# A change to a kernel

A Trainium2 kernel in raw Bass. Each change is traced through the code before it is run; then its result is given, and at the end why.

## The inputs

From the reference program:

~~~python
kernel_name = 'mk_seq_preln_d2_jaxref_r8_4b84d8'
~~~

The reference program's inputs, by name, type and shape:

~~~text
L0_attn_in_features: float32 [16, 256, 128]
L0_attn_Wq: float32 [128, 128]
L0_attn_Wk: float32 [128, 128]
L0_attn_Wv: float32 [128, 128]
L0_attn_Wo: float32 [128, 128]
L0_ffn_router_w: float32 [128, 8]
L0_ffn_router_b: float32 [8]
L0_ffn_w1: float32 [8, 128, 512]
L0_ffn_b1: float32 [8, 512]
L0_ffn_w2: float32 [8, 512, 128]
L0_ffn_b2: float32 [8, 128]
L1_attn_wq: float32 [64, 128]
L1_attn_wk: float32 [64, 128]
L1_attn_wv: float32 [64, 128]
L1_attn_wo: float32 [128, 64]
L1_ffn_w_gate: float32 [128, 8]
L1_ffn_b_gate: float32 [8]
L1_ffn_W1: float32 [8, 128, 512]
L1_ffn_b1: float32 [8, 512]
L1_ffn_W2: float32 [8, 512, 128]
L1_ffn_b2: float32 [8, 128]
~~~

## The kernel

This version passes the check below. Parts that the changes do not touch are left out, as marked.

~~~python
import concourse.bass as bass
from concourse import mybir
from concourse.alu_op_type import AluOpType as ALU
from contextlib import ExitStack
F32 = mybir.dt.float32
BF16 = mybir.dt.bfloat16
I32 = mybir.dt.int32
ACT = mybir.ActivationFunctionType
AX = mybir.AxisListType
P = 128
NSEQ, S, D = 16, 256, 128
TPS = S // P
NT = NSEQ * TPS
# ... lines 14 to 17 left out
E = 8
# ... lines 19 to 30 left out
def norm_scales(nc, t, n, start=0):
    with ExitStack() as ctx:
        step, var_ready, std_ready = t["norm_step"], t["norm_var_ready"], t["norm_std_ready"]
        block = ctx.enter_context(nc.Block(no_gpsimd_drain=True))
        stats, mean, rstd, tmp = t["stats"][:, start:NT, :], t["mean"][:, start:NT], t["rstd"][:, start:NT], t["ntmp"][:, :, start:NT]
        me, m2e, mo, m2o = stats[:, :, 1], stats[:, :, 2], stats[:, :, 4], stats[:, :, 5]
        @block.vector
        def _(dve):
            nc.vector.tensor_tensor(mean, me, mo, ALU.add)
            nc.vector.tensor_tensor(tmp[:, 0, :], me, mo, ALU.subtract)
            nc.vector.tensor_tensor(tmp[:, 1, :], m2e, m2o, ALU.add).then_inc(step, 1)
# ... lines 42 to 46 left out
            nc.vector.scalar_tensor_tensor(out=tmp[:, 3, :], in0=tmp[:, 1, :], scalar=1.0 / D, in1=tmp[:, 2, :],
                                           op0=ALU.mult, op1=ALU.add).then_inc(var_ready, 1)
# ... lines 49 to 57 left out
def scatter_rows(nc, t, scattered, k, i):
    nc.gpsimd.indirect_dma_start(out=t["queue0"], out_offset=bass.IndirectOffsetOnAxis(ap=t["rseats"][:, k, i:i + 1], axis=0),
                                 in_=t["rxr"][:, i, k, :], in_offset=None).then_inc(scattered, 16)
def causal_attention(nc, t, dram, scratch):
    NU = 12
    NB = 4
# ... lines 64 to 67 left out
    with ExitStack() as ctx:
        def sb(name, shape, dt):
            return ctx.enter_context(nc.sbuf_tensor(name, shape, dt))
        def sem(name):
            return ctx.enter_context(nc.semaphore(name))
        xn = sb("xn", [P, TPS, D], F32)
        xnT = [sb(f"xnT{i}", [D, S], F32) for i in range(NB)]
# ... lines 75 to 89 left out
        rxr, rseats, top, filled, cst = t["rxr"], t["rseats"], t["top"], t["filled"], t["cst"]
# ... lines 91 to 94 left out
        ident, identb = t["ident"], t["identb"]
# ... lines 96 to 111 left out
        o_done, rcp_ready, on_ready = sem("o_done"), sem("rcp_ready"), sem("on_ready")
        onT_done, onT_ready, out_done, x_added = sem("onT_done"), sem("onT_ready"), sem("out_done"), sem("x_added")
# ... lines 114 to 118 left out
        stats, ntmp = t["stats"], t["ntmp"]
# ... lines 120 to 151 left out
        def run(eng, body, prologue, tail):
            prologue()
            for b in range(NSEQ):
                body(b, b % NB, s1=b + LEAD < NSEQ, s2=b + 1 < NSEQ, s4=b > 0)
            tail(NSEQ - 1, (NSEQ - 1) % NB)
        @block.tensor
        def _(pe):
            def transpose_x(c, r, normed):
# ... lines 160 to 167 left out
                for s in range(TPS):
                    last = nc.tensor.transpose(mix_ps[:, bank_of(c), s * P:(s + 1) * P], xn[:, s, :], ident[:])
                last.then_inc(xnT_done, 1)
            def turn_rows(b, g, h, pair):
# ... lines 172 to 178 left out
                if bank == 1:
                    pe.wait_ge(resid_ready, min(b + LEAD, NSEQ))
                for k in range(2):
                    last = nc.tensor.transpose(mix_ps[:, bank, S + k * P:S + (k + 1) * P], rxr[:, i + k, 0, 0:D], ident[:])
# ... lines 183 to 194 left out
            def rank(g):
# ... lines 196 to 198 left out
                nc.tensor.matmul(out.rearrange("p j e -> p (j e)"), t["before"][:], rpick[:, 0:J + 1, :].rearrange("p j e -> p (j e)"),
                                 start=True, stop=False, skip_group_check=True)
                for j in range(J):
                    last = nc.tensor.matmul(out[:, j + 1:J + 1, :], t["onesb"][:],
                                            rpick[:, j:j + 1, :].to_broadcast([P, J - j, E]), start=False, stop=(j == J - 1),
                                            skip_group_check=True)
                last.then_inc(r_ranked, 1)
            def project_qk(c, r):
# ... lines 207 to 212 left out
                nc.tensor.matmul(mix_ps[:, bank_of(c), 0:S], t["wq0"][:], xnT[r][:], start=True, stop=True)
                nc.tensor.matmul(mix_ps[:, bank_of(c), S:2 * S], t["wk0"][:], xnT[r][:], start=True, stop=True).then_inc(qk_done, 1)
            def project_v(c, r, normed, projected):
# ... lines 216 to 223 left out
                for s in range(TPS):
                    last = nc.tensor.matmul(mix_ps[:, v_bank(c), s * P:(s + 1) * P], xnT[r][:, s * P:(s + 1) * P],
                                            t["wv0"][:], start=True, stop=True)
                last.then_inc(v_done, 1)
            def unit(c, r, k):
# ... lines 229 to 237 left out
                nc.tensor.matmul(bank[:, :, keys - P:keys], identb[:], t["mask_qk"][:, 0:n, :],
                                 start=True, stop=False, skip_group_check=True)
                for j in range(n):
                    last = nc.tensor.matmul(bank[:, j, :], qst[r][0:KS, h0 + j, s * P:(s + 1) * P],
                                            kst[r][0:KS, h0 + j, 0:keys], start=False, stop=True, skip_group_check=True)
# ... lines 243 to 269 left out
            def values(c, r, u):
# ... lines 271 to 276 left out
                for j in range(4):
                    nc.tensor.matmul(av_ps[32 * j:32 * j + 32, col:col + S], vaug[r % 2][:, 0, head_of(u, j), :], pT[u][:, j * S:(j + 1) * S],
                                     start=(u % 2 == 0), stop=False, tile_position=(0, 32 * j), skip_group_check=True)
                for j in range(4):
                    last = nc.tensor.matmul(av_ps[32 * j:32 * j + 32, col + P:col + S], vaug[r % 2][:, 1, head_of(u, j), :],
                                            pT[u][:, 4 * S + j * P:4 * S + (j + 1) * P], start=False, stop=(u % 2 == 1),
                                            tile_position=(0, 32 * j), skip_group_check=True)
                last.then_inc(av_done, 1)
            def transpose_o(c, r):
                pe.wait_ge(oT_ready, c + 1)
                if counts(c):
                    pe.wait_ge(x_added, c)
                pe.wait_ge(v_ready, t_v(c) * 2)
                for s in range(TPS):
                    for u in range(NQ // 2):
                        last = nc.tensor.transpose(mix_ps[:, s, u * P:(u + 1) * P], oT[r % 2][:, u, s * P:(s + 1) * P], ident[:])
                last.then_inc(o_done, 1)
            def t_v(c):
                return c + 2 if not isinstance(c, int) else min(c + 2, NSEQ)
            def transpose_on(c):
                pe.wait_ge(on_ready, 2 * (c + 1))
                for s in range(TPS):
                    last = nc.tensor.transpose(mix_ps[:, 0, s * P:(s + 1) * P], on[:, s, :], ident[:])
# ... lines 300 to 320 left out
            def body(b, r, s1=True, s2=True, s4=True):
                before, after, later = (r - 1) % NB, (r + 1) % NB, (r + LEAD) % NB
                projected = b + LEAD + 1 if s1 else NSEQ
# ... lines 324 to 380 left out
        def _(act):
            def copy_xT(c, r):
# ... lines 383 to 387 left out
                nc.scalar.copy(xnT[r][:], mix_ps[:, bank_of(c), 0:S]).then_inc(xnT_ready, 1)
            def first_part(c, r):
# ... lines 390 to 392 left out
                nc.scalar.copy(parts[r % 2][:, :, 0, :], mix_ps[:, bank_of(c), :].rearrange("p (w s) -> p w s", w=2)).then_inc(part1_ready, 1)
            def copy_mT(c, r):
# ... lines 395 to 397 left out
                nc.scalar.copy(mT[:], max_ps[:, 0, :].bitcast(BF16)[0:NPART * H, 0:S]).then_inc(mT_ready, 1)
# ... lines 399 to 404 left out
            def take_oT(c, r):
                act.wait_ge(av_done, NQ * (c + 1))
                nc.scalar.copy(oT[r % 2][:].rearrange("p u s -> p (u s)"), av_ps[:]).then_inc(oT_ready, 1)
            def copy_onT(c):
# ... lines 409 to 411 left out
                nc.scalar.copy(onT[:], mix_ps[:, 0, 0:S]).then_inc(onT_ready, 1)
# ... lines 413 to 417 left out
            def take_rows(g, h, pair):
# ... lines 419 to 425 left out
                nc.scalar.copy(rxrT[h][:, 2 * pair * P:(2 * pair + 2) * P], mix_ps[:, 1 - pair, S:2 * S]).then_inc(r_xrT_ready, 1)
            def second_rows(g, h):
                first, n = half(g, h)
                act.wait_ge(r_xr_ready, first + n)
                nc.scalar.copy(rxr[:, first:first + n, 1, 0:D], rxr[:, first:first + n, 0, 0:D]).then_inc(r_both_ready, 1)
            def take_v(c, r):
# ... lines 432 to 435 left out
                for i in range(2):
                    nc.scalar.copy(pairs[:, :, i, (DH + 1) * i:(DH + 1) * i + DH],
# ... lines 438 to 497 left out
        def _(dve):
            def token_stats(first, end, closes):
                for i in range(first, end):
                    last = nc.vector.bn_stats(stats[:, i, :], x[:, i, :])
                if closes:
                    last.then_inc(scaling, 1)
            def scales(n, first, end):
                ts = slice(first, end)
                me, m2e, mo, m2o = stats[:, ts, 1], stats[:, ts, 2], stats[:, ts, 4], stats[:, ts, 5]
                dve.wait_ge(scaling, 4 * n - 3)
                nc.vector.tensor_tensor(mean[:, ts], me, mo, ALU.add)
                nc.vector.tensor_tensor(ntmp[:, 0, ts], me, mo, ALU.subtract)
                nc.vector.tensor_tensor(ntmp[:, 1, ts], m2e, m2o, ALU.add).then_inc(scaling, 1)
# ... lines 511 to 515 left out
                nc.vector.scalar_tensor_tensor(out=ntmp[:, 3, ts], in0=ntmp[:, 1, ts], scalar=1.0 / D, in1=ntmp[:, 2, ts],
                                               op0=ALU.mult, op1=ALU.add).then_inc(var_ready, 1)
# ... lines 518 to 558 left out
            def normalise_o(c):
                dve.wait_ge(o_done, c + 1)
# ... lines 561 to 571 left out
            def add_x(c):
                dve.wait_ge(out_done, c + 1)
                xs = x[:, bass.ds(c * TPS, TPS), :].rearrange("p s d -> p (s d)")
                nc.vector.tensor_tensor(xs, mix_ps[:, 0, S:2 * S], xs, ALU.add).then_inc(x_added, 1)
                dve.wait_ge(x_added, c + 1)
                for s in range(TPS):
                    last = nc.vector.bn_stats(t["stats"][:, bass.ds(c * TPS + s, 1), :], x[:, bass.ds(c * TPS + s, 1), :])
                last.then_inc(stats_done, 1)
            done = [0]
            def link(ins):
                done[0] += 1
                ins.then_inc(r_step, 1)
                dve.wait_ge(r_step, done[0])
            def route_scales(g):
                first, n = ROUTED[g]
                ts = slice(first, first + n)
                me, m2e, mo, m2o = stats[:, ts, 1], stats[:, ts, 2], stats[:, ts, 4], stats[:, ts, 5]
                dve.wait_ge(stats_done, (first + n) // TPS)
                dve.wait_ge(xn_ready, (first + n) // TPS)
                nc.vector.tensor_tensor(mean[:, ts], me, mo, ALU.add)
                nc.vector.tensor_tensor(ntmp[:, 0, ts], me, mo, ALU.subtract)
                link(nc.vector.tensor_tensor(ntmp[:, 1, ts], m2e, m2o, ALU.add))
# ... lines 594 to 596 left out
                nc.vector.scalar_tensor_tensor(out=ntmp[:, 3, ts], in0=ntmp[:, 1, ts], scalar=1.0 / D, in1=ntmp[:, 2, ts],
                                               op0=ALU.mult, op1=ALU.add).then_inc(r_var_ready, 1)
# ... lines 599 to 602 left out
            def route_rows(g, lo, hi):
                first, n = ROUTED[g]
                for i in range(first + lo, first + min(hi, n)):
                    nc.vector.tensor_scalar(rxr[:, i, 0, 0:D], x[:, i, :], mean[:, i:i + 1], rstd[:, i:i + 1],
# ... lines 607 to 609 left out
            def take_logits(g, h):
                first, n = half(g, h)
                dve.wait_ge(r_lg_done, 2 * g + h + 1)
                nc.vector.tensor_tensor(rlg[:, 4 * h:4 * h + n, :], mix_ps[:, 0, 0:n * E].rearrange("p (t e) -> p t e", e=E),
                                        t["br0"][:].unsqueeze(1).to_broadcast([P, n, E]), ALU.add).then_inc(r_lg_read, 1)
# ... lines 615 to 629 left out
            def second_top(g):
                first, n = ROUTED[g]
                link(nc.vector.scalar_tensor_tensor(out=rl2[:, 0:n, :], in0=rpick[:, 0:n, :], scalar=MASKED, in1=rlg[:, 0:n, :],
                                                    op0=ALU.mult, op1=ALU.add))
# ... lines 634 to 640 left out
            def take_ranks(g):
# ... lines 642 to 644 left out
                link(nc.vector.tensor_tensor(rplace[:, 0:J, :], ranks[:, 0:J, :], filled[:].unsqueeze(1).to_broadcast([P, J, E]), ALU.add))
                nc.vector.tensor_tensor(filled[:], ranks[:, J, :], filled[:], ALU.add).then_inc(r_rank_read, 1)
# ... lines 647 to 654 left out
            def prologue():
# ... lines 656 to 678 left out
                nc.vector.tensor_copy(t["before"][:], t["tri"][:, 0:P])
                nc.vector.tensor_copy(t["onesb"][:], t["tri"][:, P:2 * P])
                nc.vector.tensor_copy(rxr[:, :, :, D:D + 1].bitcast(I32).rearrange("p t k a -> p t (k a)"), t["ids"][:])
# ... lines 682 to 687 left out
            def body(b, r, s1=True, s2=True, s4=True):
# ... lines 689 to 736 left out
                if s4:
                    add_x(b - 1)
            def tail(b, r):
                seat(len(ROUTED) - 1)
                normalise_o(b)
                add_x(b)
            run(dve, body, prologue, tail)
        @block.gpsimd
        def _(pool):
# ... lines 746 to 749 left out
            def drop_future(c, u):
                pool.wait_ge(probs_ready, c * NQ + u + 1)
                nc.gpsimd.tensor_tensor(turn[:, u:u + 1], t["eps"][:], t["eps"][:], ALU.add)
# ... lines 753 to 767 left out
            def prologue():
                nc.gpsimd.memset(ones_row[:], 1.0).then_inc(ones_ready, 1)
                nc.gpsimd.memset(ident[:], 0.0).then_inc(blank, 1)
# ... lines 771 to 773 left out
                for name in ("ident", "identb"):
# ... lines 775 to 856 left out
def tables(nc, dve, t, slots, b, link, counted):
    NTL = n_tiles(slots)
    cst, filled, tidx, pads = t["cst"], t["filled"], t["tidx"], t["pads"]
    tcmp, tl, ends, past, here, ef, first, row, left, padf = b
# ... lines 861 to 870 left out
    link(nc.vector.tensor_tensor_scan(ends[:], t["tri"][:, P:P + E], tl[:], 0.0, ALU.mult, ALU.add))
# ... lines 872 to 882 left out
    link(nc.vector.scalar_tensor_tensor(out=row[:], in0=ef[:], scalar=float(REGION), in1=row[:], op0=ALU.mult, op1=ALU.add))
# ... lines 884 to 897 left out
def route(nc, t, slots, w, dram, start, GT, NG):
# ... lines 899 to 903 left out
    with ExitStack() as ctx:
# ... lines 905 to 908 left out
        def sem(name):
            return ctx.enter_context(nc.semaphore(name))
        xr = [t["rxr"][:, start + i * GT:start + (i + 1) * GT, :, :] for i in range(NG)]
# ... lines 912 to 936 left out
        def _(dve):
            done = [0]
            def link(ins):
                done[0] += 1
                ins.then_inc(step, 1)
                dve.wait_ge(step, done[0])
# ... lines 943 to 954 left out
            def choose(g):
                ts, at = slice(g * GT, (g + 1) * GT), slice(start + g * GT, start + (g + 1) * GT)
                dve.wait_ge(lg_done, g + 1)
                ins = nc.vector.tensor_tensor(lg[:, ts, :], lg_ps[g % 2][:], t[f"br{w}"][:].unsqueeze(1).to_broadcast([P, GT, E]), ALU.add)
# ... lines 959 to 963 left out
                if slots == 2:
                    link(last)
                    link(nc.vector.scalar_tensor_tensor(out=l2[:], in0=pick[:, 0:GT, :], scalar=MASKED, in1=lg[:, ts, :],
                                                        op0=ALU.mult, op1=ALU.add))
                    last = pick_first(l2[:], top[:, 1, at], 1)
                last.then_inc(picked, 1)
            def seat(g):
                ts = slice(start + g * GT, start + (g + 1) * GT)
                dve.wait_ge(ranked, g + 1)
                link(nc.vector.tensor_tensor(place[:], rank_ps[:, 0:J, :], filled[:].unsqueeze(1).to_broadcast([P, J, E]), ALU.add))
                link(nc.vector.tensor_tensor(place[:], place[:], pick[:, 0:J, :], ALU.mult))
                nc.vector.tensor_tensor(filled[:], rank_ps[:, J, :], filled[:], ALU.add).then_inc(rank_read, 1)
# ... lines 976 to 995 left out
            if slots == 2:
                link(nc.vector.tensor_scalar(gtmp[:, 2, :], gtmp[:, 1, :], 1.0, None, ALU.add))
# ... lines 998 to 1003 left out
        def _(act):
            for g in range(NG):
                for h in range(2):
# ... lines 1007 to 1010 left out
                    nc.scalar.copy(xrT[h][:, 0:rows], xT_ps[h][:, 0:rows]).then_inc(xT_ready, 1)
                if slots == 2:
                    act.wait_ge(xr_ready, GT * (g + 1))
                    nc.scalar.copy(xr[g][:, :, 1, 0:D], xr[g][:, :, 0, 0:D]).then_inc(both_ready, 1)
# ... lines 1015 to 1021 left out
        def _(pe):
            def logits(g):
                for h in range(2):
# ... lines 1025 to 1028 left out
                    for k in range(cuts[h + 1] - cuts[h]):
                        last = nc.tensor.transpose(xT_ps[h][:, k * P:(k + 1) * P], xr[g][:, cuts[h] + k, 0, 0:D], t["ident"][:])
# ... lines 1031 to 1039 left out
            def rank(g):
# ... lines 1041 to 1044 left out
                nc.tensor.matmul(rank_ps[:].rearrange("p j e -> p (j e)"), t["before"][:], pick[:].rearrange("p j e -> p (j e)"),
                                 start=True, stop=False, skip_group_check=True)
                for j in range(J):
                    last = nc.tensor.matmul(rank_ps[:, j + 1:J + 1, :], t["onesb"][:],
                                            pick[:, j:j + 1, :].to_broadcast([P, J - j, E]), start=False, stop=(j == J - 1),
                                            skip_group_check=True)
# ... lines 1051 to 1070 left out
def experts(nc, t, slots, w, ys):
    W = (w + 1) * (D + 1)
    NI, pads, tidx, queue = n_tiles(slots) // 2, t["pads"], t["tidx"], t[f"queue{w}"]
    ident, wpack = t["ident"], t[f"wpack{w}"]
    with ExitStack() as ctx:
# ... lines 1076 to 1079 left out
        def sem(name):
            return ctx.enter_context(nc.semaphore(name))
        xt, xT, hT, yt = sb("xt", [P, 2, W], 4), sb("xT", [P, 2 * RT]), sb("hT", [P, 2, FC, RT]), t["yt"]
# ... lines 1083 to 1146 left out
        def _(dve):
# ... lines 1148 to 1161 left out
            def take_y(i, r):
# ... lines 1163 to 1166 left out
                ins = nc.vector.tensor_tensor(yt[par][:], y_ps[par][:, 0:2 * RT].rearrange("p (s d) -> p s d", d=D), wb[r][:, :, PK:PK + D],
                                              ALU.add)
                if not w:
                    ins.then_inc(y_ready, 1)
                else:
                    ins.then_inc(biased, 1)
                    dve.wait_ge(biased, i + 1)
                    for s in range(2):
                        last = nc.vector.scalar_tensor_tensor(out=yt[par][:, s, :], in0=yt[par][:, s, :], scalar=xt[r][:, s, W - 1:W],
                                                              in1=xt[r][:, s, D + 1:W - 1], op0=ALU.mult, op1=ALU.add)
# ... lines 1177 to 1189 left out
        def _(act):
            def take_xT(i, par):
# ... lines 1192 to 1194 left out
                nc.scalar.copy(xT[par][:], xT_ps[:, 0:2 * RT]).then_inc(xT_ready, 1)
# ... lines 1196 to 1214 left out
        def _(pe):
            def transpose_in(i, r):
# ... lines 1217 to 1219 left out
                for s in range(2):
                    last = nc.tensor.transpose(xT_ps[:, s * P:(s + 1) * P], xt[r][:, s, 0:D], ident[:])
# ... lines 1222 to 1230 left out
                        last = nc.tensor.matmul(h_ps[par][:, s, c * RT:(c + 1) * RT], wb[r][:, s, c * P:(c + 1) * P],
                                                xT[par][:, s * RT:(s + 1) * RT], start=True, stop=True)
                    last.then_inc(h_done, 1)
            def second(i, r):
                par = r % 2
                if counts(i - 1):
                    pe.wait_ge(y_ready, i - 1)
                for s in range(2):
                    pe.wait_ge(hT_ready, i * 2 + s + 1)
                    for c in range(FC):
                        last = nc.tensor.matmul(y_ps[par][:, s * D:(s + 1) * D], hT[par][:, s, c, :],
                                                wb[r][:, s, FF + FC + c * D:FF + FC + (c + 1) * D], start=(c == 0), stop=(c == FC - 1))
                last.then_inc(y_done, 1)
            transpose_in(0, 0)
            def body(i, r):
                first = isinstance(i, int) and i == 0
                if first:
                    hidden(i, r)
                if has(i + 1):
                    transpose_in(i + 1, (r + 1) % 4)
                if has(i) and not first:
                    hidden(i, r)
                if has(i - 1):
                    second(i - 1, (r - 1) % 4)
            run(pe, body)
def wait_results(sp, t, slots, w):
    for par in range(2):
        sp.wait_ge(t[f"y_stored{w}"][par], 16 * (n_tiles(slots) // 2))
DL = 64
SCALED = ((0, 2), (2, 4), (6, 4), (10, 3), (13, 3))
LATER = ((0, 8), (8, 8), (16, 8), (24, 4), (28, 4))
PIECES = ((0, 2), (2, 2), (4, 4), (8, 4), (12, 4), (16, 4), (20, 4), (24, 8))
def bridge(nc, t, dram, ys):
    AHEAD, WEIGHED, LAG, LAST = 6, 9, 3, 4
    W = D + E
    x, mean, rstd, stats, ntmp, ident = t["x"], t["mean"], t["rstd"], t["stats"], t["ntmp"], t["ident"]
    gates, top, filled, cst = t["gates"], t["top"], t["filled"], t["cst"]
    rxr, rseats, scattered, loaded = t["rxr"], t["rseats"], t["scattered"], t["loaded"]
    ys_v = ys.rearrange("(k t p) d -> k p t d", k=2, p=P)
    o = E + NTHR + n_tiles(2)
    region = cst[:, o:o + E]
    with ExitStack() as ctx:
        def sb(name, shape, dt=F32):
            return ctx.enter_context(nc.sbuf_tensor(f"{name}_1", shape, dt))
        def ps(name):
            return ctx.enter_context(nc.psum_tensor(f"{name}_1", [P, 512], F32))
        def sem(name):
            return ctx.enter_context(nc.semaphore(f"{name}_1"))
        back = sb("back", [P, 2, NT, D])
        AT, B, BT, centre, wrc = sb("AT", [D, D]), sb("B", [D, W]), sb("BT", [D, D]), sb("centre", [D, D]), sb("wrc", [D, E])
        xn = [sb(f"xn{i}", [P, TPS, D]) for i in range(2)]
        xnT = [sb(f"xnT{i}", [D, S]) for i in range(2)]
        g_sb, t1 = [sb(f"g{i}", [D, D]) for i in range(2)], [sb(f"t1{i}", [D, D]) for i in range(2)]
        m_sb = [sb(f"m{i}", [D, W + E]) for i in range(2)]
        shift, turn = sb("shift", [P, NT]), sb("turn", [P, 2 * len(LATER)])
        terms, lg, gexp, gsum = sb("terms", [P, NT, 2 * E]), sb("lg", [P, NT, E]), sb("gexp", [P, 8, E]), sb("gsum", [P, 8])
        cand, cmax = sb("cand", [P, 8, E]), sb("cmax", [P, 8])
        pick, place, posf = sb("pick", [P, 9, E], BF16), sb("place", [P, 8, E]), sb("posf", [P, 8])
        bufs = table_buffers(sb, 1)
        x_ps, g_ps, t1_ps, m_ps, rank_ps = (ps(n) for n in ("x_ps", "g_ps", "t1_ps", "m_ps", "rank_ps"))
        o_ps = [ps(f"o_ps{i}") for i in range(2)]
        weighed, added, combined, step = sem("weighed"), sem("added"), sem("combined"), sem("step")
# ... lines 1293 to 1299 stand in the diff
        closes = {n + k - 1 - AHEAD: i for i, (n, k) in enumerate(SCALED) if n + k > AHEAD}
        routed = {(first + n) // TPS: g for g, (first, n) in enumerate(LATER)}
        halves = [(g, first + h, 4) for g, (first, n) in enumerate(LATER) for h in range(0, n, 4)]
        SLOTS = NSEQ + LAST
        def piece_of(j):
            return [c for c, (first, n) in enumerate(PIECES) if first <= j < first + n][0]
        def rows_at(i):
            return [h for h, (g, first, n) in enumerate(halves) if sum(LATER[g]) // TPS + 2 + (first - LATER[g][0]) // 4 == i]
        def choices(i):
            return [g for g, (first, n) in enumerate(LATER) if (first + n) // TPS + 1 == i]
        def roots(i):
            return 2 + sum(c < i for c in closes) + sum(a < i for a in routed)
        @block.sync
        def _(sp):
            wait_results(sp, t, 2, 0)
            for c, (first, n) in enumerate(PIECES):
                for k in range(2):
                    sp.dma_start(back[:, k, first:first + n, :], ys_v[k][:, first:first + n, :]).then_inc(loaded[c], 16)
            load_pack(nc, sp, t, dram, 1)
            store_tails(sp, t, counted, 0, 1)
        @block.gpsimd
        def _(pool):
            def scatter(j):
                g = [n for n, (first, k) in enumerate(LATER) if first <= j < first + k][0]
                pool.wait_ge(seated, g + 1)
                pool.wait_ge(xr_ready, j + 1)
                pool.wait_ge(gated, g + 1)
                nc.gpsimd.indirect_dma_start(out=t["queue1"], out_offset=bass.IndirectOffsetOnAxis(ap=rseats[:, 0, j:j + 1], axis=0),
                                             in_=rxr[:, j, :, :].rearrange("p k a -> p (k a)"), in_offset=None).then_inc(scattered, 16)
            for j in range(NT):
                pool.wait_ge(weighed, j + 1)
                nc.gpsimd.tensor_tensor(x[:, j, :], back[:, 0, j, :], x[:, j, :], ALU.add).then_inc(added, 1)
            for j in range(NT):
                scatter(j)
        @block.scalar
        def _(act):
            def weigh(c):
                for j in range(TPS * c, TPS * c + TPS):
                    act.wait_ge(loaded[piece_of(j)], 32)
                    nc.scalar.mul(back[:, 0, j, :], back[:, 0, j, :], gates[:, 0, j:j + 1]).then_inc(weighed, 1)
            def deviations(n, first, k):
                act.wait_ge(var_ready, n + 1)
                nc.scalar.activation(ntmp[:, 4, first:first + k], ntmp[:, 3, first:first + k], ACT.Sqrt, bias=t["eps"][:]).then_inc(std_ready, 1)
            def take_xg(i):
                act.wait_ge(g_done, i + 1)
                if i >= 2:
                    act.wait_ge(o_done, i - 1)
                nc.scalar.copy(xnT[i % 2][:], x_ps[:, 0:S])
                nc.scalar.copy(g_sb[i % 2][:], g_ps[:, 0:D]).then_inc(xg_ready, 1)
            def take_m(i):
                act.wait_ge(m_done, i + 1)
                if i >= 2:
                    act.wait_ge(o_done, i - 1)
                nc.scalar.copy(m_sb[i % 2][:, 0:W], m_ps[:, 0:W]).then_inc(m_ready, 1)
            def take_t1(i):
                act.wait_ge(t1_done, i + 1)
# ... lines 1356 to 1364 stand in the diff
                n = LATER[g][1]
                act.wait_ge(gate_in, g + 1)
                nc.scalar.activation(gexp[:, 0:n, :], gexp[:, 0:n, :], ACT.Exp).then_inc(gate_exp, 1)
            def prepare(function, column):
                nc.scalar.activation(turn[:, column:column + 1], t["eps"][:], function)
            act.wait_ge(ab_done, 1)
            nc.scalar.copy(AT[:], t1_ps[:, 0:D])
            nc.scalar.mul(B[:, 0:D], m_ps[:, 0:D], (3.0 / DL) ** 0.5)
            nc.scalar.mul(BT[:], x_ps[:, 0:D], (3.0 / DL) ** 0.5)
            for i in range(2):
                nc.scalar.copy(m_sb[i][:, W:W + E], g_ps[:, 0:E])
            nc.scalar.copy(wrc[:], g_ps[:, 0:E]).then_inc(ab_ready, 1)
            act.wait_ge(ab_done, 2)
            nc.scalar.copy(B[:, D:W], rank_ps[:, 0:E]).then_inc(ab_ready, 1)
            weigh(0)
            weigh(1)
            deviations(0, 0, 4)
            for c in range(2, WEIGHED):
                weigh(c)
                if c == AHEAD:
                    deviations(1, 4, 8)
            for i in range(SLOTS):
                if i < NSEQ:
                    take_xg(i)
                if 0 <= i - 1 < NSEQ:
                    take_m(i - 1)
                if i - 1 in closes:
                    n, k = SCALED[closes[i - 1]]
                    deviations(roots(i - 1), TPS * n, TPS * k)
                if i - 1 in routed:
                    deviations(roots(i - 1), *LATER[routed[i - 1]])
                    prepare(ACT.Exp, 2 * routed[i - 1])
                if i + WEIGHED < NSEQ:
# ... lines 1398 to 1403 stand in the diff
                    weigh_choice(g)
                    if g < len(LATER) - 1:
                        prepare(ACT.Sqrt, 2 * g + 1)
            store_tails(act, t, counted, E // 2, 1)
        @block.tensor
        def _(pe):
            def turn(i):
                pe.wait_ge(xn_ready, i + 1)
                if i:
                    pe.wait_ge(xg_ready, i)
                for s in range(TPS):
                    nc.tensor.transpose(x_ps[:, s * P:(s + 1) * P], xn[i % 2][:, s, :], ident[:])
                for s in range(TPS):
                    last = nc.tensor.matmul(g_ps[:, 0:D], xn[i % 2][:, s, :], xn[i % 2][:, s, :], start=(s == 0), stop=(s == TPS - 1))
                last.then_inc(g_done, 1)
            def first_product(i):
                pe.wait_ge(xg_ready, i + 1)
                if i:
                    pe.wait_ge(t1_ready, i)
                nc.tensor.matmul(t1_ps[:, 0:D], g_sb[i % 2][:], AT[:], start=True, stop=True).then_inc(t1_done, 1)
            def second_product(i):
                pe.wait_ge(t1_ready, i + 1)
                if i:
                    pe.wait_ge(m_ready, i)
                nc.tensor.matmul(m_ps[:, 0:W], t1[i % 2][:], B[:], start=True, stop=True).then_inc(m_done, 1)
# ... lines 1429 to 1437 stand in the diff
                pe.wait_ge(picked, g + 1)
                if g:
                    pe.wait_ge(seated, g)
                out = rank_ps[:, 0:(J + 1) * E].rearrange("p (j e) -> p j e", e=E)
                nc.tensor.matmul(out.rearrange("p j e -> p (j e)"), t["before"][:], pick[:, 0:J + 1, :].rearrange("p j e -> p (j e)"),
                                 start=True, stop=False, skip_group_check=True)
                for j in range(J):
                    last = nc.tensor.matmul(out[:, j + 1:J + 1, :], t["onesb"][:], pick[:, j:j + 1, :].to_broadcast([P, J - j, E]),
                                            start=False, stop=(j == J - 1), skip_group_check=True)
                last.then_inc(ranked, 1)
            nc.tensor.matmul(t1_ps[:, 0:D], t["wkv1"][:, 0:D], t["wq1"][:], start=True, stop=True)
            nc.tensor.matmul(m_ps[:, 0:D], t["wkv1"][:, D:2 * D], t["wo1"][:], start=True, stop=True)
            nc.tensor.matmul(x_ps[:, 0:D], t["wo1"][:], t["wkv1"][:, D:2 * D], start=True, stop=True)
            pe.wait_ge(centre_ready, 1)
            nc.tensor.matmul(g_ps[:, 0:E], centre[:], t["wr1"][:], start=True, stop=True).then_inc(ab_done, 1)
            pe.wait_ge(ab_ready, 1)
            nc.tensor.matmul(rank_ps[:, 0:E], BT[:], wrc[:], start=True, stop=True).then_inc(ab_done, 1)
            pe.wait_ge(ab_ready, 2)
            for i in range(SLOTS):
                if i < NSEQ:
                    turn(i)
                if 0 <= i - 1 < NSEQ:
                    second_product(i - 1)
                if i < NSEQ:
                    first_product(i)
                if 0 <= i - 1 < NSEQ:
                    outputs(i - 1)
                for g in choices(i - 1):
                    rank(g)
        @block.vector
        def _(dve):
            done = [0]
            def link(ins):
                done[0] += 1
                ins.then_inc(step, 1)
                dve.wait_ge(step, done[0])
            def over_e(a):
                return a.unsqueeze(2).to_broadcast([P, a.shape[1], E])
            def combine_rows(c):
                for j in range(TPS * c, TPS * c + TPS):
                    dve.wait_ge(added, j + 1)
                    nc.vector.scalar_tensor_tensor(out=x[:, j, :], in0=back[:, 1, j, :], scalar=gates[:, 1, j:j + 1],
                                                   in1=x[:, j, :], op0=ALU.mult, op1=ALU.add).then_inc(combined, 1)
                for j in range(TPS * c, TPS * c + TPS):
                    dve.wait_ge(combined, j + 1)
                    last = nc.vector.bn_stats(stats[:, j, :], x[:, j, :])
                return last
            def scales(first, n):
                ts = slice(first, first + n)
                me, m2e, mo, m2o = stats[:, ts, 1], stats[:, ts, 2], stats[:, ts, 4], stats[:, ts, 5]
                nc.vector.tensor_tensor(mean[:, ts], me, mo, ALU.add)
                nc.vector.tensor_tensor(ntmp[:, 0, ts], me, mo, ALU.subtract)
                link(nc.vector.tensor_tensor(ntmp[:, 1, ts], m2e, m2o, ALU.add))
                nc.vector.tensor_scalar(mean[:, ts], mean[:, ts], 0.5, None, ALU.mult)
                link(nc.vector.scalar_tensor_tensor(out=ntmp[:, 2, ts], in0=ntmp[:, 0, ts], scalar=0.25, in1=ntmp[:, 0, ts],
                                                    op0=ALU.mult, op1=ALU.mult))
                nc.vector.scalar_tensor_tensor(out=ntmp[:, 3, ts], in0=ntmp[:, 1, ts], scalar=1.0 / D, in1=ntmp[:, 2, ts],
                                               op0=ALU.mult, op1=ALU.add).then_inc(var_ready, 1)
            def inverse(n, first, k):
                dve.wait_ge(std_ready, n + 1)
                link(nc.vector.reciprocal(rstd[:, first:first + k], ntmp[:, 4, first:first + k]))
            def normalise(i):
                if i >= 2:
                    dve.wait_ge(g_done, i - 1)
                for s in range(TPS):
# ... lines 1503 to 1517 stand in the diff
                nc.vector.tensor_tensor(lg[:, ts, :], lg[:, ts, :], terms[:, ts, 0:E], ALU.add)
            def choose(g):
                first, n = LATER[g]
                ts = slice(first, first + n)
                src, topk = lg[:, ts, :], top[:, 0, ts]
                nc.vector.scalar_tensor_tensor(out=shift[:, ts], in0=mean[:, ts], scalar=-1.0, in1=rstd[:, ts],
                                               op0=ALU.mult, op1=ALU.mult).then_inc(shift_ready, 1)
                link(nc.vector.tensor_tensor(src, src, over_e(rstd[:, ts]), ALU.mult))
                link(nc.vector.tensor_tensor(src, src, t["br1"][:].unsqueeze(1).to_broadcast([P, n, E]), ALU.add))
                link(nc.vector.reduce_max(topk, src, axis=AX.X))
                link(nc.vector.tensor_tensor(cand[:, 0:n, :], src, over_e(topk), ALU.is_equal))
                link(nc.vector.tensor_tensor(cand[:, 0:n, :], cand[:, 0:n, :], cst[:, 0:E].unsqueeze(1).to_broadcast([P, n, E]), ALU.mult))
                link(nc.vector.reduce_max(cmax[:, 0:n], cand[:, 0:n, :], axis=AX.X))
                if g:
                    dve.wait_ge(ranked, g)
                    if n < LATER[g - 1][1]:
                        link(nc.vector.memset(pick[:, n, :], 0.0))
                nc.vector.tensor_tensor(pick[:, 0:n, :], cand[:, 0:n, :], over_e(cmax[:, 0:n]), ALU.is_equal).then_inc(picked, 1)
                dve.wait_ge(picked, g + 1)
                if g:
                    dve.wait_ge(gated, g)
                nc.vector.tensor_tensor(gexp[:, 0:n, :], src, over_e(topk), ALU.subtract).then_inc(gate_in, 1)
            def gate(g):
                first, n = LATER[g]
                dve.wait_ge(gate_exp, g + 1)
                link(nc.vector.reduce_sum(gsum[:, 0:n], gexp[:, 0:n, :], axis=AX.X))
                nc.vector.reciprocal(rxr[:, first:first + n, 1, D], gsum[:, 0:n]).then_inc(gated, 1)
            def seat(g):
                first, n = LATER[g]
                ranks = rank_ps[:, 0:(n + 1) * E].rearrange("p (j e) -> p j e", e=E)
                dve.wait_ge(ranked, g + 1)
                link(nc.vector.tensor_tensor(place[:, 0:n, :], ranks[:, 0:n, :], filled[:].unsqueeze(1).to_broadcast([P, n, E]), ALU.add))
                nc.vector.tensor_tensor(filled[:], ranks[:, n, :], filled[:], ALU.add)
                link(nc.vector.tensor_tensor(place[:, 0:n, :], place[:, 0:n, :], pick[:, 0:n, :], ALU.mult))
                link(nc.vector.reduce_sum(posf[:, 0:n], place[:, 0:n, :], axis=AX.X))
                nc.vector.tensor_copy(rseats[:, 0, first:first + n], posf[:, 0:n]).then_inc(seated, 1)
                dve.wait_ge(seated, g + 1)
            nc.vector.tensor_scalar(centre[:], ident[:], -1.0 / D, None, ALU.add).then_inc(centre_ready, 1)
            nc.vector.memset(pick[:], 0.0)
            link(nc.vector.tensor_copy(filled[:], region))
            combine_rows(0)
            link(combine_rows(1))
            scales(0, 4)
            combine_rows(2)
            inverse(0, 0, 4)
            normalise(0)
            for c in range(3, AHEAD):
                last = combine_rows(c)
            link(last)
            scales(4, 8)
            for i in range(SLOTS):
                if i == 1:
                    inverse(1, 4, 8)
                if i + 1 < NSEQ:
                    normalise(i + 1)
                if i + AHEAD < NSEQ:
                    last = combine_rows(i + AHEAD)
                    if i in closes:
                        link(last)
                        n, k = SCALED[closes[i]]
                        scales(TPS * n, TPS * k)
                for g in choices(i - (LAG - 1)):
# ... lines 1580 to 1588 stand in the diff
                if i - 1 in closes:
                    n, k = SCALED[closes[i - 1]]
                    inverse(roots(i - 1), TPS * n, TPS * k)
                if i - 1 in routed:
                    inverse(roots(i - 1), *LATER[routed[i - 1]])
                for g in choices(i):
                    choose(g)
            tables(nc, dve, t, 1, bufs, link, counted)
def program(nc, dram):
    ys = nc.dram_tensor("expert_rows", (2 * NT * P, D), F32).ap()
    scratch = [nc.dram_tensor(f"parts_scratch{i}", (2, NPART, DH, H, S), BF16).ap() for i in range(2)]
    with ExitStack() as ctx:
        t = {"queue0": nc.dram_tensor("expert_queues0", (E * REGION, D + 1), F32).ap(), "queue1": nc.dram_tensor("expert_queues1", (E * REGION, 2 * (D + 1)), F32).ap(), "packs_loaded": ctx.enter_context(nc.semaphore("packs_loaded")), "scattered": ctx.enter_context(nc.semaphore("scattered"))}
        for name in ("norm_step", "norm_var_ready", "norm_std_ready"):
            t[name] = ctx.enter_context(nc.semaphore(name))
        t["tails_stored"] = ctx.enter_context(nc.semaphore("tails_stored"))
        t["yt"] = [ctx.enter_context(nc.sbuf_tensor(f"yt{i}", [P, 2, D], F32)) for i in range(2)]
        for w in range(2):
            t[f"y_stored{w}"] = [ctx.enter_context(nc.semaphore(f"y_stored{w}{i}")) for i in range(2)]
        t["loaded"] = [ctx.enter_context(nc.semaphore(f"loaded{i}")) for i in range(8)]
        def alloc(c, *named):
            for name, shape, dt in named:
                t[name] = c.enter_context(nc.sbuf_tensor(name, shape, dt))
        alloc(ctx, ("x", [P, NT, D], F32), ("stats", [P, NT, 6], F32), ("mean", [P, NT], F32), ("rstd", [P, NT], F32),
              ("ntmp", [P, 5, NT], F32), ("eps", [P, 1], F32), ("ident", [P, P], F32), ("identb", [P, P], BF16),
              ("wr0", [D, E], F32), ("br0", [P, E], F32), ("wr1", [D, E], F32), ("br1", [P, E], F32),
              ("cst", [P, NCST], F32), ("ids", [P, NT, 2], I32), ("tri", [P, 2 * P], F32), ("before", [P, P], BF16), ("onesb", [P, P], BF16),
              ("wq1", [DL, D], F32), ("wkv1", [DL, 2 * D], F32), ("wo1", [DL, D], F32),
              ("gates", [P, 2, NT], F32), ("pads", [P, n_tiles(2)], I32), ("tidx", [P, 2, n_tiles(2)], I32), ("tails", [P, E], I32), ("nothing", [P, 2 * (D + 1)], F32),
              ("rxr", [P, NT, 2, D + 1], F32), ("rseats", [P, 2, NT], mybir.dt.uint32), ("top", [P, 2, NT], F32), ("filled", [P, E], F32))
        with ExitStack() as c1:
            alloc(c1, ("wq0", [D, D], F32), ("wk0", [D, D], F32), ("wv0", [D, D], F32), ("wo0", [D, D], F32),
                  ("mask_qk", [P, 4, P], BF16))
            t["qst"] = [c1.enter_context(nc.sbuf_tensor(f"qst{i}", [P, H, S], BF16)) for i in range(4)]
            t["kst"] = [c1.enter_context(nc.sbuf_tensor(f"kst{i}", [P, H, S], BF16)) for i in range(4)]
            t["vaug"] = [c1.enter_context(nc.sbuf_tensor(f"vaug{i}", [P, TPS, H, 32], F32)) for i in range(2)]
            causal_attention(nc, t, dram, scratch)
        alloc(ctx, ("wpack0", [P, E, PK + D], F32), ("wpack1", [P, E, PK + D], F32))
        norm_scales(nc, t, 0, LATE)
        route(nc, t, 2, 0, dram, LATE, 5, 2)
        experts(nc, t, 2, 0, ys)
        bridge(nc, t, dram, ys)
        experts(nc, t, 1, 1, dram["out"])
def kernel(**inputs):
    import numpy as _np
    import concourse.bacc as _bacc
    from concourse.bass_utils import run_bass_kernel_spmd as _run
    def lay(a):
        return _np.ascontiguousarray(a)
    def by_feature(w):
        return lay(w.reshape(H, DH, D).transpose(2, 1, 0).reshape(D, D))
    def pack(w1, b1, w2):
        w1, b1, w2 = (_np.asarray(a) for a in (w1, b1, w2))
        parts = [w1, b1.reshape(E, FC, P).transpose(0, 2, 1), w2.reshape(E, FC, P, D).transpose(0, 2, 1, 3).reshape(E, P, FF)]
        return lay(_np.concatenate(parts, axis=2).transpose(1, 0, 2))
    nc = _bacc.Bacc("TRN2", target_bir_lowering=False, num_devices=1)
    i = {k: _np.asarray(v) for k, v in inputs.items()}
    x = i["L0_attn_in_features"]
    ntl = n_tiles(2)
    shape_constants = _np.concatenate([_np.broadcast_to(v, (P, len(v))) for v in (
        E - _np.arange(E), RT * _np.arange(NTHR), _np.arange(ntl), REGION * _np.arange(E), _np.arange(E))]
# ... lines 1650 to 1670 left out
~~~

## The check

Each version is built for the chip and then run in the instruction-level simulator with its race detector on. The run must end, and the outputs must be finite and agree with the reference within bounds. A version can fail by a data race, a semaphore race, a deadlock, NaN or inf, wrong values, a read of memory that it has not written, or a refusal by the build. The simulator fills memory that was never written with NaN and refuses most reads of bytes that still belong to an earlier tile.

## Change 1, to the kernel above

~~~diff
--- before.py
+++ after.py
@@ -1293,7 +1293,8 @@
         var_ready, std_ready, shift_ready = sem("var_ready"), sem("std_ready"), sem("shift_ready")
         centre_ready, ab_done, ab_ready = sem("centre_ready"), sem("ab_done"), sem("ab_ready")
         xn_ready, g_done, xg_ready, t1_done, t1_ready = sem("xn_ready"), sem("g_done"), sem("xg_ready"), sem("t1_done"), sem("t1_ready")
-        m_done, m_ready, o_done, x_added = sem("m_done"), sem("m_ready"), sem("o_done"), sem("x_added")
+        m_done, m_ready, o_done, o_read = sem("m_done"), sem("m_ready"), sem("o_done"), sem("o_read")
+        o_taken = sem("o_taken")
         xr_ready, picked, ranked, seated = sem("xr_ready"), sem("picked"), sem("ranked"), sem("seated")
         counted, gate_in, gate_exp, gated = sem("counted"), sem("gate_in"), sem("gate_exp"), sem("gated")
         block = ctx.enter_context(nc.Block(no_gpsimd_drain=True))
@@ -1356,9 +1357,14 @@
                 if i >= 2:
                     act.wait_ge(m_done, i - 1)
                 nc.scalar.copy(t1[i % 2][:], t1_ps[:, 0:D]).then_inc(t1_ready, 1)
+            def take_x(i):
+                out = o_ps[i % 2][:, 0:TPS * (W + E)].rearrange("p (s d) -> p s d", s=TPS)
+                act.wait_ge(o_read, i + 1)
+                nc.scalar.copy(rxr[:, i * TPS:(i + 1) * TPS, 1, 0:D], out[:, :, 0:D]).then_inc(o_taken, 1)
             def route_rows(h):
                 g, first, n = halves[h]
                 act.wait_ge(shift_ready, g + 1)
+                act.wait_ge(o_taken, (first + n) // TPS)
                 for j in range(first, first + n):
                     nc.scalar.activation(rxr[:, j, 0, 0:D], rxr[:, j, 1, 0:D], ACT.Identity, bias=shift[:, j:j + 1], scale=rstd[:, j:j + 1]).then_inc(xr_ready, 1)
             def weigh_choice(g):
@@ -1398,6 +1404,8 @@
                     weigh(i + WEIGHED)
                 if i < NSEQ:
                     take_t1(i)
+                if 0 <= i - 2 < NSEQ:
+                    take_x(i - 2)
                 for h in rows_at(i):
                     route_rows(h)
                 for g in choices(i - 1):
@@ -1429,9 +1437,13 @@
             def outputs(i):
                 pe.wait_ge(m_ready, i + 1)
                 if i >= 2:
-                    pe.wait_ge(x_added, i - 1)
+                    pe.wait_ge(o_read, i - 1)
+                    pe.wait_ge(o_taken, i - 1)
                 for s in range(TPS):
-                    last = nc.tensor.matmul(o_ps[i % 2][:, s * (W + E):(s + 1) * (W + E)], xnT[i % 2][:, s * P:(s + 1) * P], m_sb[i % 2][:], start=True, stop=True)
+                    nc.tensor.matmul(o_ps[i % 2][:, s * (W + E):(s + 1) * (W + E)], xnT[i % 2][:, s * P:(s + 1) * P], m_sb[i % 2][:],
+                                     start=True, stop=False, skip_group_check=True)
+                    last = nc.tensor.matmul(o_ps[i % 2][:, s * (W + E):s * (W + E) + D], ident[:], x[:, i * TPS + s, :],
+                                            start=False, stop=True, skip_group_check=True)
                 last.then_inc(o_done, 1)
             def rank(g):
                 J = LATER[g][1]
@@ -1503,15 +1515,13 @@
                     j = i * TPS + s
                     last = nc.vector.tensor_scalar(xn[i % 2][:, s, :], x[:, j, :], mean[:, j:j + 1], rstd[:, j:j + 1], ALU.subtract, ALU.mult)
                 last.then_inc(xn_ready, 1)
-            def add_x(i):
+            def take_o(i):
                 out = o_ps[i % 2][:, 0:TPS * (W + E)].rearrange("p (s d) -> p s d", s=TPS)
                 dve.wait_ge(o_done, i + 1)
-                nc.vector.tensor_tensor(rxr[:, i * TPS:(i + 1) * TPS, 1, 0:D], out[:, :, 0:D], x[:, i * TPS:(i + 1) * TPS, :], ALU.add)
-                nc.vector.tensor_copy(terms[:, i * TPS:(i + 1) * TPS, :], out[:, :, D:W + E]).then_inc(x_added, 1)
-                dve.wait_ge(x_added, i + 1)
-                for j in range(i * TPS, (i + 1) * TPS):
-                    last = nc.vector.bn_stats(stats[:, j, :], rxr[:, j, 1, 0:D])
-                return last
+                for s in range(TPS):
+                    nc.vector.bn_stats(stats[:, i * TPS + s, :], out[:, s, 0:D])
+                nc.vector.tensor_copy(terms[:, i * TPS:(i + 1) * TPS, :], out[:, :, D:W + E]).then_inc(o_read, 1)
+                dve.wait_ge(o_read, i + 1)
             def join_terms(first, n):
                 ts = slice(first, first + n)
                 link(nc.vector.tensor_tensor(lg[:, ts, :], terms[:, ts, E:2 * E], over_e(ntmp[:, 4, ts]), ALU.mult))
@@ -1580,9 +1590,8 @@
                     seat(g)
                     gate(g)
                 if 0 <= i - 1 < NSEQ:
-                    last = add_x(i - 1)
+                    take_o(i - 1)
                     if i in routed:
-                        link(last)
                         dve.wait_ge(xn_ready, i)
                         join_terms(*LATER[routed[i]])
                         scales(*LATER[routed[i]])
~~~

### Trace

1. The diff, hunk by hunk.
 - Semaphores: `x_added` becomes `o_read`, and `o_taken` is new.
 - ACT: new `take_x(i)` copies the first D columns of `o_ps[i % 2]` into `rxr[:, 2i:2i+2, 1, 0:D]`, and `route_rows` gains a wait on `o_taken`.
 - ACT slot loop: `take_x(i - 2)` goes after `take_t1(i)`.
 - PE `outputs`: waits on `o_read` and `o_taken`; each half becomes two matmuls, the second adding `x` through `ident`.
 - DVE: `add_x` becomes `take_o`; `bn_stats` reads PSUM, the copy to `terms` stays, and the addition goes.
 - DVE loop: calls `take_o`; `link(last)` goes.

2. Names. The printed bridge has no remaining use of `x_added` or `add_x`; the other `x_added` belongs to `causal_attention`. The net growth is one semaphore and no tile. This closes.

3. Accumulation flags in `outputs`. W = 128 + 8 = 136 and W + E = 144, so half 0 covers columns 0..143 and half 1 covers 144..287 of one 512-column bank. Does the second `start=True` destroy half 0?
 - Half 0: the start matmul clears the bank's bits, overwrites 0..143 and sets those bits. The ident matmul on 0..127 has `start=False`, finds set bits and adds.
 - Half 1: the start matmul clears every bit of the bank and writes 144..287. The ident matmul adds onto 144..271.
 The Trainium skill's PSUM page says that `first_mm` clears bits and not data over the bank, and that matmuls land in issue order. Half 0 is finished before its bits go, so its data stands. The groups follow one another and are never open together.

4. Operands of the new matmul. `ident[:]` is [128,128] and `x[:, i*2+s, :]` is [128,128], both fp32 in SBUF, and the output is [128,128]. The product ident.T @ x is x itself, so columns 0..127 hold product plus x, which is the removed sum. The columns 128..143 that go to `terms` are untouched by it, so the logits are the same. The uncovered columns never receive `stop=True`; `skip_group_check=True` is set, and the skill gives `last_mm` no effect on the hardware.

5. Who orders PE's new read of `x`? The last writer of row j is the DVE `scalar_tensor_tensor` in `combine_rows`, carrying `.then_inc(combined, 1)`, and DVE itself does `dve.wait_ge(combined, j + 1)`. Later `normalise(i)` increments `xn_ready`, and PE's `turn(i)` does `pe.wait_ge(xn_ready, i + 1)` ahead of `outputs(i)`. For i = 0, rows 0 and 1 are combined before `normalise(0)`. For i = 7, `combine_rows(7)` runs in DVE slot 1 and `normalise(7)` in slot 6. For i = 15, they run in slots 9 and 14. The GpSimd addition comes before that through `added`. Nothing printed in the bridge writes those rows afterwards. Ordered.

6. Reuse of the `o_ps` bank. `outputs(i)` writes bank i % 2, last read for i-2. Now there are two readers, DVE and ACT. `pe.wait_ge(o_read, i - 1)` and `pe.wait_ge(o_taken, i - 1)` both count tile i-2: at i = 2 each needs 1, at i = 15 each needs 14. Do DVE and ACT collide in the bank? `take_x(i)` has `act.wait_ge(o_read, i + 1)`, and `o_read` is on `take_o`'s final copy, after the `bn_stats` reads; the skill has VectorE strict FIFO, with the next op not starting before the pipe empties. DVE's next tile uses the other bank, and its return to this bank needs `o_done` i+3, behind `o_taken`. No overlap remains.

7. Removed `link(last)`. Do `scales` and `join_terms` see landed `stats` and `terms`? The `bn_stats` writes precede the `tensor_copy` whose increment is followed by `dve.wait_ge(o_read, i + 1)`. With `i in routed`, the take covers tile i-1, the last of that group; for g = 0, i = 4 and rows 0..7 are complete. The retained `dve.wait_ge(xn_ready, i)` protects `mean`. The wait that went with the link is replaced by the `o_read` wait.

8. Writers and readers of `rxr`. `rxr[..., 1, 0:D]` is now written by ACT and read by `route_rows` on ACT after `act.wait_ge(o_taken, (first + n) // TPS)`. Half (0,4): runs at slot 6 and needs 2, while `take_x(4)` has been issued in that slot. Half (4,4): slot 7, needs 4. Half (28,4): slot 18, needs 16; `take_x(15)` is issued in slot 17. The scatter reads the whole row after `pool.wait_ge(xr_ready, j + 1)`, which ACT raised after those waits. DVE's reciprocal writes only column D and is covered by `gated`. Earlier users of `rxr` sit in other blocks.

9. Deadlock. ACT slot i: `take_x(i-2)` needs DVE's `take_o(i-2)` in DVE slot i-1, which needs PE's `outputs(i-2)` in PE slot i-1. That in turn needs `take_m(i-2)` in ACT slot i-1 and `take_x(i-4)` in ACT slot i-2. All lie behind ACT slot i.
 - First trip, i = 2: `take_x(0)` needs `outputs(0)`, which has no bank wait.
 - Middle, i = 9: `take_x(7)` needs DVE slot 8, before whose take come `normalise(9)`, `combine_rows(14)` (weighed in ACT slot 5), and `seat`/`gate` for choices(6), none. For DVE slot 7, choices(5) gives g = 0: `gate` needs `weigh_choice(0)` in ACT slot 6, and that slot's `take_x(4)` needs DVE slot 5.
 - Last: ACT slot 17 needs DVE slot 16, PE slot 16 and `take_x(13)` in ACT slot 15.
 Of `outputs`, `take_xg(i)` still needs only `o_done` i-1. No cycle appears.

10. Legality and counters. `bn_stats` reads one PSUM tensor, permitted for VectorE; the ACT copy reads fp32 PSUM and writes SBUF. `o_read` rises only on DVE and `o_taken` only on ACT, both as monotone counts met by one source.

11. Weighing. The riskiest new access is PE's overwrite of a bank now read by two engines, closed by the pair of waits on `o_read` and `o_taken`; next is the bit clearing between the halves, closed by finishing half 0 first. No traced step leads to a failure, so the forecast is a pass, with small residual doubt about rounding of the statistics from the PE sum.

Verdict before the run: it passes the check (chance of passing: 90 in 100).

### Result

The version passed the check. It also gave the right result on a Trainium2 chip.

## Why change 1 passed

A near version failed with a data race:

~~~text
PsumBankConflict: PSUM bank conflict (core 0): Activation READ(o_ps0_1) and the earlier DVE READ(o_ps0_1) both use PSUM bank 5, partitions 0-31, and nothing orders them: the earlier instruction is DVE instruction #853 and engine Activation is only synchronized with DVE instructions through #839.
Prior Instruction I-8678 : DVE TensorCopy out=[dt.float32@terms_1_set:[[512, 128], [1, 32]]] in=[dt.float32@o_ps0_1_set+128:[[512, 128], [144, 2], [1, 16]]]  update:S[x_added_1]++1
Current Instruction I-7896 : ACT TensorCopy wait:S[o_done_1]>=1 out=[dt.float32@rxr_set+129:[[8256, 128], [258, 2], [1, 128]]] in=[dt.float32@o_ps0_1_set:[[512, 128], [144, 2], [1, 128]]]  update:S[o_taken_1]++1
~~~

From that version to this one:

~~~diff
--- before.py
+++ after.py
@@ -1294,5 +1294,5 @@
         centre_ready, ab_done, ab_ready = sem("centre_ready"), sem("ab_done"), sem("ab_ready")
         xn_ready, g_done, xg_ready, t1_done, t1_ready = sem("xn_ready"), sem("g_done"), sem("xg_ready"), sem("t1_done"), sem("t1_ready")
-        m_done, m_ready, o_done, x_added = sem("m_done"), sem("m_ready"), sem("o_done"), sem("x_added")
+        m_done, m_ready, o_done, o_read = sem("m_done"), sem("m_ready"), sem("o_done"), sem("o_read")
         o_taken = sem("o_taken")
         xr_ready, picked, ranked, seated = sem("xr_ready"), sem("picked"), sem("ranked"), sem("seated")
@@ -1360,9 +1360,10 @@
             def take_x(i):
                 out = o_ps[i % 2][:, 0:TPS * (W + E)].rearrange("p (s d) -> p s d", s=TPS)
-                act.wait_ge(o_done, i + 1)
+                act.wait_ge(o_read, i + 1)
                 nc.scalar.copy(rxr[:, i * TPS:(i + 1) * TPS, 1, 0:D], out[:, :, 0:D]).then_inc(o_taken, 1)
             def route_rows(h):
                 g, first, n = halves[h]
                 act.wait_ge(shift_ready, g + 1)
+                act.wait_ge(o_taken, (first + n) // TPS)
                 for j in range(first, first + n):
                     nc.scalar.activation(rxr[:, j, 0, 0:D], rxr[:, j, 1, 0:D], ACT.Identity, bias=shift[:, j:j + 1], scale=rstd[:, j:j + 1]).then_inc(xr_ready, 1)
@@ -1404,6 +1405,6 @@
                 if i < NSEQ:
                     take_t1(i)
-                if 0 <= i - 1 < NSEQ:
-                    take_x(i - 1)
+                if 0 <= i - 2 < NSEQ:
+                    take_x(i - 2)
                 for h in rows_at(i):
                     route_rows(h)
@@ -1437,5 +1438,5 @@
                 pe.wait_ge(m_ready, i + 1)
                 if i >= 2:
-                    pe.wait_ge(x_added, i - 1)
+                    pe.wait_ge(o_read, i - 1)
                     pe.wait_ge(o_taken, i - 1)
                 for s in range(TPS):
@@ -1520,6 +1521,6 @@
                 for s in range(TPS):
                     nc.vector.bn_stats(stats[:, i * TPS + s, :], out[:, s, 0:D])
-                nc.vector.tensor_copy(terms[:, i * TPS:(i + 1) * TPS, :], out[:, :, D:W + E]).then_inc(x_added, 1)
-                dve.wait_ge(x_added, i + 1)
+                nc.vector.tensor_copy(terms[:, i * TPS:(i + 1) * TPS, :], out[:, :, D:W + E]).then_inc(o_read, 1)
+                dve.wait_ge(o_read, i + 1)
             def join_terms(first, n):
                 ts = slice(first, first + n)
~~~

The riskiest place is the bank `o_ps[i % 2]`, which now has two reading engines: DVE in `take_o` and ACT in `take_x`. The line that keeps them apart is `act.wait_ge(o_read, i + 1)`. `o_read` rides on DVE's last access to tile i's bank, the copy to `terms`, so ACT begins only after DVE has finished there.

The near version had `act.wait_ge(o_done, i + 1)` instead, which released ACT as soon as PE finished, alongside DVE. Its message names exactly that pair: the DVE TensorCopy from `o_ps0_1` to `terms_1`, and the ACT TensorCopy with `wait:S[o_done_1]>=1`. They read different columns (in each half of 144, the last 16 against the first 128), but the same bank. The PSUM page gives the rule: two engines on one bank and quadrant collide, reads against reads included, disjoint columns too.

On the return to a bank, PE's `pe.wait_ge(o_read, i - 1)` and `pe.wait_ge(o_taken, i - 1)` cover both readers. The accumulation also holds: each half's ident matmul follows its own `start=True` matmul, and half 0 is complete before half 1 clears the bits.

The added `act.wait_ge(o_taken, (first + n) // TPS)` orders ACT's write of `rxr` before ACT's read; a run without that line alone is not shown.

The trace in hindsight. Step 6 decided it: `act.wait_ge(o_read, i + 1)` keeps ACT behind DVE's reads of the bank. Three counts were taken again. Step 6 says DVE's return to the bank "needs `o_done` i+3, behind `o_taken`". That is right as a count for tile i+2, so it stands. Step 9 says "`combine_rows(14)` (weighed in ACT slot 5)"; `weigh(i + WEIGHED)` with WEIGHED = 9 gives slot 5, so it stands too. Step 5's "`combine_rows(7)` runs in DVE slot 1 and `normalise(7)` in slot 6" also recounts. One remark in step 6 is too strong: that the next VectorE op does not start before the pipe empties. The VectorE page adds that a next op that is not held starts earlier. The step holds without it, by the strict FIFO order and the increment on DVE's last access. The pass, on the simulator and on the chip, settles the doubt about the rounding of the statistics.

To carry over. When a second engine begins to read a PSUM bank, check that it waits on the first reader's last access and not only on the matmul, since two reads of one bank and quadrant collide even at disjoint columns; check too that the next matmul into the bank waits for both readers.
